# A change to a kernel

A Trainium2 kernel in raw Bass. Each change is traced through the code before it is run; then its result is given, and at the end why.

## The inputs

The reference program's inputs, by name, type and shape:

~~~text
L0_attn_x: float32 [8, 512, 128]
L0_attn_Wq: float32 [128, 128]
L0_attn_bq: float32 [128]
L0_attn_Wdown: float32 [128, 32]
L0_attn_bdown: float32 [32]
L0_attn_Wup: float32 [32, 256]
L0_attn_bup: float32 [256]
L0_attn_Wout: float32 [128, 128]
L0_attn_bout: float32 [128]
L0_ffn_ln1_weight: float32 [128]
L0_ffn_ln1_bias: float32 [128]
L0_ffn_ln2_weight: float32 [128]
L0_ffn_ln2_bias: float32 [128]
L0_ffn_qkv_weight: float32 [192, 128]
L0_ffn_proj_weight: float32 [128, 128]
L0_ffn_router_weight: float32 [128, 8]
L0_ffn_moe_w1: float32 [8, 128, 256]
L0_ffn_moe_w2: float32 [8, 256, 128]
~~~

## The kernel

This version passes the check below. Parts that the changes do not touch are left out, as marked.

~~~python
from contextlib import ExitStack
import numpy as np
import concourse.bass as bass
from concourse import mybir
F32 = mybir.dt.float32
BF16 = mybir.dt.bfloat16
U32 = mybir.dt.uint32
ALU = mybir.AluOpType
ACT = mybir.ActivationFunctionType
AX_X = mybir.AxisListType.X
P = 128
S, T, D = 8, 512, 128
TT = T // P
NT = S * TT
H, HD = 16, 8
LAT = 32
G, QH = 4, 4
GW = (QH + 2) * HD
QKV = G * GW
E, FF, TOPK = 8, 256, 2
FH = FF // P
CAP = int(np.ceil(S * T * TOPK / E * 1.25))
CT = CAP // P
SLOTS = E * CAP
HALVES = NT * E // P
EPS = 1e-5
SCALE = float(1.0 / np.sqrt(np.float32(HD)))
# ... lines 28 to 46 stand in the diff
    expert_d = nc.dram_tensor("expert_rows", (SLOTS + TOPK * CAP, D), F32, kind="Internal").ap()
    with ExitStack() as ctx:
        def sb(name, shape, dt=F32):
# ... lines 50 to 54 left out
        def room(of, at, *shape):
            n = int(np.prod(shape))
            names = [f"a{k}" for k in range(len(shape))]
            return of[:, at:at + n].rearrange(f"p ({' '.join(names)}) -> p {' '.join(names)}", **dict(zip(names, shape)))
        first = dict(identf=identf, ln1w=ln1w, wqkv=wqkv, ln1b=ln1b, wrouter=wrouter, ln2w=ln2w)
# ... lines 60 to 65 left out
        C = {n: sb("c_" + n, sizes[n], BF16 if n in ("tri", "allones", "earlier") else F32) for n in [*first, *later]}
# ... lines 67 to 71 left out
        xn_all = sb("xn_all", [P, TT, S, D])
        rows_all = sb("rows_all", [P, TT * S * ROW])
        block_q = room(rows_all, 0, TT, G, S, QH * HD)
        block_kv = sb("block_kv", [P, TT, S, ZQ - D])
        z2x = room(rows_all, 0, TT, S, ROW)
        xr = room(rows_all, 0, S, TT, D)
        qkv_h = sb("qkv_h", [P, 3, S, TT * D])
        q_all, k_all, v_all = (qkv_h[:, i] for i in range(3))
        prod = sb("prod", [P, 6 * H * H * HD])
        prodA, prodB, prodC = (room(prod, i * 2 * H * H * HD, 2, H * H * HD) for i in range(3))
        zeros = room(prodC[:, 1, :], 0, 1, ROW)
        score = sb("score", [P, 2, TT * H * H])
# ... lines 84 to 90 stand in the diff
        wx = room(flat, 0, 7, D)
        wpx = room(flat, 896, PQ)
        zT = room(flat, 2048, 2, S * P)
        bT = room(flat, 4096, S * P)
        block_out = room(flat, 5120, 2, S, D)
        less0, only0 = room(flat, 7168, P), room(flat, 7296, P)
        wqkv_s, router_s = room(flat, 7424, QKV), room(flat, 7616, E)
        spread2, spread2b, wprojT = room(flat, 7680, P), room(flat, 7808, P), room(flat, 7936, P)
        rlog = room(flat, 8064, NT, E)
        rtmp = room(flat, 8320, NT, E)
        xe = room(flat, 0, 2, CT, ROW)
        xeT = room(flat, 2 * CT * ROW, CAP)
        hT = room(flat, 2 * CT * ROW + CAP, FH, CAP)
        ye = room(flat, 2 * CT * ROW + 3 * CAP, 2, CT, D)
# ... lines 105 to 111 stand in the diff
        UNIT = S * (S + 1) // 2 * QH * HD
        def from_key(kind, par, t):
            at = (t * S - t * (t - 1) // 2) * QH * HD
            return room(prod, (2 * kind + par) * 2 * UNIT, 2, UNIT)[:, :, at:at + (S - t) * QH * HD]
# ... lines 116 to 122 stand in the diff
        onehot = room(flat, 2048, TOPK, NT, E)
        place = room(flat, 2560, NT, E)
        kept = room(flat, 2816, NT, E)
        placed = room(flat, 3072, TOPK, NT, E)
# ... lines 127 to 131 left out
        gate_e, to_e, none_e = sb("gate_e", [P, 2, CT]), sb("to_e", [P, 2, CT]), sb("none_e", [P, 2, CT])
        to_at = sb("to_at", [P, 2, CT], U32)
        tot16 = sb("tot16", [P, NT * E], BF16)
        mask16 = sb("mask16", [P, NT, E], BF16)
# ... lines 136 to 141 stand in the diff
            qk_prod qk_score s_max s_diff s_exp s_sum s_rsum v_placed pv_prod pv_ready unit_kept
            proj_ready h1_done proj_read spread2_done dev2_done off2_done z2_done row_of_logits
            route diff_done route_exp mask_done tot_ready tot_kept pos_ready index_done zero_done zero_out zero_rows scattered
            own qk_pair qk_summed row_diff row_exp pv_made pv_summed ao_done ao_ready aoT_done attn_ready attn_done
            part_ready part_kept told gate_known to_known
            tail_in tail_sum silu_done gate_done res_done""".split()
        W = {n: sem(n) for n in names}
# ... lines 149 to 153 left out
        def wait_past(eng, name, count):
            if count > 0:
                eng.wait_ge(W[name] if isinstance(name, str) else name, count)
        n_first, n_consts = 16 * len(first), 16 * len(later)
        chunks = [(i, min(T, CAP - i)) for i in range(0, CAP, T)]
        assert len(chunks) == 3
        PARTS = 3 + 3 * FH + 3
        def mrow(name, h, end=None):
            return mom[:, rows_of.index(name), h * S:(end or h + 1) * S]
        def turn_of(kind, h, g):
            k = TURNS.index((kind, h, g))
            return k + 1, bank[k % 2]
        def piece_of(kind, i, j):
# ... lines 167 to 172 stand in the diff
        def block_key(h, par, t):
# ... lines 174 to 189 stand in the diff
            return eng.tensor_tensor(dst.rearrange("p (h g d) -> p h g d", h=H, g=H),
                                     q_all[:, s, at].rearrange("p (h d) -> p h d", d=HD).unsqueeze(2).broadcast_to([P, H, H, HD]),
                                     k_all[:, s, at].rearrange("p (g d) -> p g d", d=HD).unsqueeze(1).broadcast_to([P, H, H, HD]), ALU.mult)
        def pv_product(eng, s, a):
            p = score[:, s % 2, a * H * H:(a + 1) * H * H].rearrange("p (h g) -> p h g", g=H)
            v = v_all[:, s, a * D:(a + 1) * D]
            if head_outside(s):
                return eng.tensor_tensor(value_buf[a].rearrange("p (h g d) -> p h g d", g=H, h=H),
                                         p.unsqueeze(3).broadcast_to([P, H, H, HD]),
                                         v.rearrange("p (g d) -> p g d", g=H).unsqueeze(1).broadcast_to([P, H, H, HD]), ALU.mult)
            return eng.tensor_tensor(value_buf[a].rearrange("p (h d g) -> p h d g", g=H, h=H),
# ... lines 201 to 203 left out
        def _(sp):
            def load_x(h):
                sp.dma_start(xn_all[:, h], x.rearrange("s (a p) d -> p a s d", p=P)[:, h]).then_inc(x_in[h], 16)
            load_x(0)
            for n, src in first.items():
                sp.dma_start(C[n][:], src).then_inc(W["first_in"], 16)
            for h in range(1, TT):
                load_x(h)
            for n, src in later.items():
                sp.dma_start(C[n][:], src).then_inc(W["consts_in"], 16)
            sp.wait_ge(W["zero_done"], 1)
            for k in range(CT):
                sp.dma_start(slots_d[k * E * P:(k + 1) * E * P, :].rearrange("(p a) d -> p a d", p=P),
                             zeros.broadcast_to([P, E, ROW])).then_inc(W["zero_out"], 16)
            for s in range(S):
                sp.dma_start(expert_d[1 + s * E * P:1 + (s + 1) * E * P, :].rearrange("(p a) d -> p a d", p=P),
                             zeros[:, :, 0:D].broadcast_to([P, E, D])).then_inc(W["zero_rows"], 16)
# ... lines 221 to 231 left out
            sp.wait_ge(W["piece_ready"], len(PIECES))
            load_rows(0)
            load_rows(1)
            sp.dma_start(xr, x.rearrange("s (a p) d -> p (s a) d", p=P).rearrange("p (s a) d -> p s a d", a=TT)).then_inc(W["tail_in"], 16)
# ... lines 236 to 241 left out
            for par in range(2):
                sp.wait_ge(ye_out[par], 16 * CT * (E // 2))
            for s in range(S):
                sp.dma_start(yg[:, s].rearrange("p a k d -> p a (k d)"),
                             expert_d[1 + s * T * TOPK:1 + (s + 1) * T * TOPK, :].rearrange("(a p k) d -> p a (k d)", p=P, k=TOPK)).then_inc(moe_in[s], 16)
            for s in range(S):
                sp.wait_ge(W["res_done"], s + 1)
                sp.dma_start(out[s].rearrange("(a p) d -> p a d", p=P), xr[:, s]).then_inc(y_out[s % 2], 16)
# ... lines 250 to 252 left out
        def _(dve):
# ... lines 254 to 273 left out
            def spreads(h, end, mean, dev, done):
                J = slice(h * S, end * S)
                dve.wait_ge(W["moments"], count["moments"])
                even, odd, mean, dev, dif, sq = stat[:, J, 1], stat[:, J, 4], *(mrow(n, h, end) for n in (mean, dev, "dif", "sq"))
                V.tensor_tensor(mean, even, odd, ALU.add)
                V.tensor_tensor(dif, even, odd, ALU.subtract)
                link("moments", V.tensor_tensor(sq, stat[:, J, 2], stat[:, J, 5], ALU.add))
                V.tensor_scalar(mean, mean, 0.5, None, ALU.mult)
                link("moments", V.tensor_tensor(dif, dif, dif, ALU.mult))
                V.scalar_tensor_tensor(dev, dif, float(D // 4), sq, ALU.mult, ALU.add).then_inc(W[done], 1)
            def scales(h, end, nth):
                dve.wait_ge(W["dev_done"], nth)
                at = rows_of.index("inv")
# ... lines 287 to 296 stand in the diff
                i.then_inc(W["zb_done"], 1)
            def normed(h):
                dve.wait_ge(W["zb_part"], h + 1)
                dve.wait_ge(W["zb_done"], h + 1)
                for s in range(S):
                    i = V.tensor_scalar(xn_all[:, h, s, :], xn_all[:, h, s, :], mrow("mean", h)[:, s:s + 1], mrow("inv", h)[:, s:s + 1],
                                        ALU.subtract, ALU.mult)
                i.then_inc(W["xn_done"], 1)
            def fold():
                dve.wait_ge(W["first_in"], n_first)
                V.tensor_scalar(keep[:], C["identf"][:, 0:1], -1.0, 1.0, ALU.mult, ALU.add)
                V.tensor_copy(only0[:, 0:1], C["ln1b"][:])
                V.tensor_scalar(less0, C["identf"][:], C["identf"][:, 0:1], None, ALU.subtract).then_inc(W["folds_made"], 1)
# ... lines 310 to 315 left out
            twice_normed(0)
# ... lines 317 to 319 left out
            spreads(1, TT, "mean", "spread", "spread_done")
            normed(0)
            scales(1, TT, 2)
            twice_normed(1)
            def scores_of_unit(u):
# ... lines 325 to 335 stand in the diff
            def values_of_unit(u):
                h, par = u // 2, u % 2
                dve.wait_ge(W["s_exp"], u + 1)
                wait_past(dve, "unit_kept", u - 1)
                V.tensor_reduce(ssum[par], sc2[par], AX_X, ALU.add).then_inc(W["s_sum"], 1)
                wait_past(dve, "pv_ready", u - 1)
                dve.wait_ge(W["v_placed"], h + 1)
                v = bank[VALUE_BANK][:, 0:S * G * HD].rearrange("p (s g d) -> p s g d", s=S, g=G)
                for t in range(S):
                    i = V.tensor_tensor(from_key(1, par, t).rearrange("p l (m d) -> p l m d", d=HD),
                                        sc2[par][:, :, t * QH:, t].unsqueeze(3).broadcast_to([P, 2, (S - t) * QH, HD]),
# ... lines 347 to 350 left out
            def keep_unit(u):
# ... lines 352 to 354 left out
                if u >= 4 and par == 0:
                    dve.wait_ge(W["turned"], turn_of("b", h - 2, 1)[0])
                for l in range(2):
                    at = (2 * par + l) * QH * HD
                    i = V.tensor_tensor(block_out[:, h % 2, :, at:at + QH * HD].rearrange("p s (q d) -> p s q d", d=HD),
                                        bank[SUM_BANK][:, l * S * QH * HD:(l + 1) * S * QH * HD].rearrange("p (s q d) -> p s q d", s=S, q=QH),
                                        ssum[par][:, l].rearrange("p (s q) -> p s q", s=S).unsqueeze(3).broadcast_to([P, S, QH, HD]), ALU.mult)
                i.then_inc(W["unit_kept"], 1)
            def step(ins):
                link("route", ins)
# ... lines 365 to 371 stand in the diff
                    dve.wait_ge(W["proj_ready"], 3 * h + j + 1)
                    i = V.tensor_tensor(xn_all[:, h, lo:hi, :], bank[b][:, 0:(hi - lo) * PQ].rearrange("p (s c) -> p s c", c=PQ)[:, :, 0:D],
                                        xn_all[:, h, lo:hi, :], ALU.add)
                i.then_inc(W["h1_done"], 1)
                dve.wait_ge(W["row_of_logits"], h + 1)
                for b, lo, hi in PROJ_GROUPS:
                    i = V.tensor_tensor(rlog[:, h * S + lo:h * S + hi], bank[b][:, 0:(hi - lo) * PQ].rearrange("p (s c) -> p s c", c=PQ)[:, :, D:],
                                        rlog[:, h * S + lo:h * S + hi], ALU.add)
# ... lines 380 to 384 left out
            def centred(h, end):
                J = slice(h * S, end * S)
                dve.wait_ge(W["router_kept"], 1)
                dve.wait_ge(W["proj_read"], end)
                step(V.tensor_tensor(rtmp[:, J], wide(mrow("mean2", h, end)), each(router[:, 0:E], (end - h) * S), ALU.mult))
                step(V.tensor_tensor(rtmp[:, J], rlog[:, J], rtmp[:, J], ALU.subtract))
            def choices(h, end, nth):
# ... lines 392 to 394 left out
                V.scalar_tensor_tensor(mrow("off2", h, end), mrow("mean2", h, end), -1.0, mrow("inv2", h, end), ALU.mult, ALU.mult).then_inc(W["off2_done"], 1)
                step(V.tensor_tensor(rtmp[:, J], rtmp[:, J], wide(mrow("inv2", h, end)), ALU.mult))
# ... lines 397 to 399 left out
                for k in range(TOPK):
                    hot = by_token(onehot[:, k], h, end)
                    top = mrow("dif" if k == 0 else "sq", h, end)
                    step(V.tensor_reduce(top, lg, AX_X, ALU.max))
                    step(V.tensor_tensor(t8, lg, wide(top), ALU.is_equal))
                    step(V.tensor_tensor(t8, t8, each(C["rev8"][:], n), ALU.mult))
                    step(V.tensor_reduce(t1, t8, AX_X, ALU.max))
                    if k == 0:
                        step(V.tensor_tensor(t8, t8, wide(t1), ALU.is_equal))
                        V.scalar_tensor_tensor(lg, t8, NEG, lg, ALU.mult, ALU.add)
                        step(V.tensor_copy(hot, apart(t8)))
                    else:
# ... lines 412 to 419 stand in the diff
                if u >= 4 and u % 2 == 0:
                    residual(u // 2 - 2)
# ... lines 422 to 429 stand in the diff
            spreads(0, TT - 1, "mean2", "dev2", "spread2_done")
            dve.wait_ge(W["spread2_done"], 1)
            centred(0, TT - 1)
# ... lines 433 to 436 left out
            spreads(TT - 1, TT, "mean2", "dev2", "spread2_done")
# ... lines 438 to 440 left out
            V.tensor_tensor(tmp1[:], mrow("sq", 0, TT), mrow("dif", 0, TT), ALU.subtract).then_inc(W["diff_done"], 1)
# ... lines 442 to 454 left out
            step(V.tensor_tensor(place, pos, each(ebase1[:], NT), ALU.add))
            step(V.scalar_tensor_tensor(kept, pos, float(CAP), place, ALU.is_lt, ALU.mult))
            step(V.tensor_tensor(flat_ne(placed), flat_ne(onehot), kept.rearrange("p n e -> p (n e)").unsqueeze(1).broadcast_to([P, TOPK, NT * E]), ALU.mult))
            step(V.tensor_reduce(slot[:], placed, AX_X, ALU.add))
            step(V.tensor_scalar(other[:], slot[:], 0.0, None, ALU.is_equal))
            step(V.scalar_tensor_tensor(placed[:, 0, 0:TOPK * NT // E].rearrange("p n e -> p (n e)").rearrange("p (k n) -> p k n", k=TOPK), dump, 1.0, other[:], ALU.add, ALU.mult))
            behind = placed[:, 0, 0:TOPK * NT // E].rearrange("p n e -> p (n e)").rearrange("p (k n) -> p k n", k=TOPK)
            V.scalar_tensor_tensor(scatter_at[:], slot[:], -1.0, behind, ALU.add, ALU.add).then_inc(W["index_done"], 1)
            def own(ins):
# ... lines 464 to 487 stand in the diff
                own(V.reciprocal(hsum[:, s % 2], hsum[:, s % 2]))
            def values(s, p):
                wait_past(dve, "pv_summed", len([i for i in PE_PV if i < s]))
                for a in (2 * p, 2 * p + 1):
                    m = pv_product(V, s, a)
                if s in PE_PV:
# ... lines 494 to 496 left out
                own(m)
                own(V.tensor_reduce(k_all[:, s, 2 * p * D:2 * (p + 1) * D], prodB_C[:, 2 * p:2 * p + 2].rearrange("p l (m g) -> p (l m) g", g=H), AX_X, ALU.add))
            def normalize(s):
                if s in PE_PV:
                    dve.wait_ge(W["pv_summed"], PE_PV.index(s) + 1)
                    src = bank[HEAD_BANK]
                else:
                    src = k_all[:, s]
# ... lines 505 to 517 stand in the diff
            pairs(0, 1)
            for s in range(S):
                differences(s)
# ... lines 521 to 526 left out
                if s - 1 in PE_PV:
# ... lines 528 to 537 left out
        def _(pe):
            M = nc.tensor
            def turn(kind, h, g, src):
                k, dst = turn_of(kind, h, g)
                wait_past(pe, "turn_kept", k - 2)
                for a in range(TT):
                    i = M.transpose(dst[:, a * P:(a + 1) * P], src[:, g * TT + a, :], C["identf"][:])
                i.then_inc(W["turned"], 1)
# ... lines 546 to 548 left out
            pe.wait_ge(W["scaled_made"], 1)
            M.matmul(bank[5][:, 0:QKV], less0, wqkv_s, start=True, stop=False)
            M.matmul(bank[5][:, 0:QKV], only0, C["wqkv"][:], start=False, stop=True)
# ... lines 552 to 563 stand in the diff
                    for i in range(2):
                        m = M.matmul(dst[:, i * ZQ:(i + 1) * ZQ], zT[:, h % 2, (2 * j + i) * P:(2 * j + i + 1) * P], wz[:], start=True, stop=True)
                    m.then_inc(W["piece_ready"], 1)
# ... lines 567 to 579 left out
            def turn_normed(h):
                pe.wait_ge(W["xn_done"], h + 1)
                for g in range(2):
# ... lines 583 to 588 stand in the diff
                for t in range(S):
                    i = M.matmul(total[:, :, t * QH:, :], C["identf"][:], from_key(1, par, t).rearrange("p l (m d) -> p l m d", d=HD),
                                 start=(t == 0), stop=(t == S - 1))
# ... lines 592 to 596 left out
            def project_block(h):
# ... lines 598 to 602 left out
                for b, lo, hi in PROJ_GROUPS:
                    pe.wait_ge(W["turn_kept"], turn_of("b", h, 0 if hi <= TT else 1)[0])
                    for s in range(lo, hi):
                        i = M.matmul(bank[b][:, (s - lo) * PQ:(s - lo + 1) * PQ], bT[:, s * P:(s + 1) * P], wpx, start=True, stop=True)
                    i.then_inc(W["proj_ready"], 1)
            def project_heads(s):
                pe.wait_ge(W["wx_kept"], 1)
                pe.wait_ge(W["turn_kept"], turn_of("x", TT - 1, s // TT)[0])
# ... lines 611 to 617 stand in the diff
                if u >= 2 and u % 2 == 0:
                    turn_block(u // 2 - 1)
# ... lines 620 to 624 left out
                if u in PX_AFTER:
                    project_heads(PX_AFTER[u])
# ... lines 627 to 640 left out
            def expert(e):
                par = e % 2
                def free(k):
                    if PARTS * e + k >= BANKS:
                        pe.wait_ge(W["part_kept"], PARTS * e + k - BANKS + 1)
# ... lines 646 to 659 left out
                for q in range(3):
                    dst = free(3 + 3 * FH + q)
                    pe.wait_ge(W["part_kept"], PARTS * e + 3 + 3 * (FH - 1) + q + 1)
                    for a in range(4 * q, min(4 * q + 4, CT)):
                        for f in range(FH):
                            i = M.matmul(dst[:, (a % 4) * P:(a % 4 + 1) * P], hT[:, f, a * P:(a + 1) * P],
# ... lines 666 to 674 stand in the diff
                i.then_inc(W["qk_summed"], 1)
            def sum_values(s):
                n = PE_PV.index(s)
                pe.wait_ge(W["pv_made"], n + 1)
                wait_past(pe, "ao_done", PE_PV[n - 1] + 1 if n else 0)
                for g in range(H):
                    i = M.matmul(bank[HEAD_BANK].rearrange("p (a h d) -> p a h d", a=TT, h=H), C["identf"][:],
                                 prodB_C.rearrange("p a (h g d) -> p g a h d", g=H, h=H)[:, g], start=(g == 0), stop=(g == H - 1))
                i.then_inc(W["pv_summed"], 1)
            def attention_out(s):
                pe.wait_ge(W["ao_done"], s + 1)
# ... lines 686 to 694 left out
            def tail_sum(s):
                wait_past(pe, "silu_done", s - BANKS + 1)
                dst = bank[s % BANKS].rearrange("p (a d) -> p a d", a=TT)
                M.matmul(dst, C["identf"][:], xn_all[:, :, s, :], start=True, stop=False)
# ... lines 699 to 701 left out
                i.then_inc(W["tail_sum"], 1)
            pe.wait_ge(W["h1_done"], TT)
# ... lines 704 to 718 stand in the diff
                project_heads(s)
            attention_out(2)
            pe.wait_ge(W["index_done"], 1)
            pe.wait_ge(W["piece_kept"], len(PIECES))
            for e in range(E):
                expert(e)
            attention_out(3)
# ... lines 726 to 731 stand in the diff
            sum_values(6)
            pe.wait_ge(W["part_kept"], PARTS * E)
            for s in range(S - 2):
                tail_sum(s)
            sum_values(7)
# ... lines 737 to 741 left out
        def _(act):
            A = nc.scalar
# ... lines 744 to 764 stand in the diff
                    A.copy(block_q[:, h, :, 2 * j:2 * j + 2, :].rearrange("p g a c -> p a g c"), two[:, :, 0:D].rearrange("p a (g c) -> p a g c", g=G))
                    A.copy(block_kv[:, h, 2 * j:2 * j + 2, :], two[:, :, D:]).then_inc(W["piece_kept"], 1)
            def keep_normed(h):
                for g in range(2):
                    k, src = turn_of("x", h, g)
                    act.wait_ge(W["turned"], k)
                    A.activation(v_all[:, g * TT:(g + 1) * TT, h * D:(h + 1) * D], src[:].rearrange("p (s d) -> p s d", s=TT), ACT.Identity,
                                 bias=C["identf"][:, 0:1], scale=keep[:]).then_inc(W["turn_kept"], 1)
# ... lines 773 to 776 left out
            def keep_heads(s):
                for a in range(TT):
                    k, src = piece_of("px", s, a)
# ... lines 780 to 793 stand in the diff
            def exponentials_of_unit(u):
                act.wait_ge(W["s_diff"], u + 1)
                A.activation(sc2[u % 2], sc2[u % 2], ACT.Exp, scale=SCALE).then_inc(W["s_exp"], 1)
            def second_roots(h, end, nth):
                act.wait_ge(W["spread2_done"], nth)
                A.activation(mrow("dev2", h, end), mrow("dev2", h, end), ACT.Sqrt, bias=eps[:, 0:1], scale=1.0 / D).then_inc(W["dev2_done"], 1)
            def rows_of_slots(h):
                act.wait_ge(W["off2_done"], 1 if h < TT - 1 else 2)
                act.wait_ge(W["qk_prod"], 2 * TT * S)
                for s in range(S):
                    i = A.activation(z2x[:, h, s, 2:2 + D], xn_all[:, h, s, :], ACT.Identity, bias=mrow("off2", h)[:, s:s + 1], scale=mrow("inv2", h)[:, s:s + 1])
                i.then_inc(W["z2_done"], 1)
            def first_roots(h, end, nth):
                act.wait_ge(W["spread_done"], nth)
                A.activation(mrow("dev_z", h, end), mrow("spread", h, end), ACT.Sqrt, bias=eps[:, 1:2], scale=(1.0 + EPS) / D)
                A.activation(mrow("dev", h, end), mrow("spread", h, end), ACT.Sqrt, bias=eps[:, 0:1], scale=1.0 / D).then_inc(W["dev_done"], 1)
            act.wait_ge(W["filled"], 2)
            first_roots(0, 1, 1)
            act.wait_ge(W["first_in"], n_first)
            A.activation(wqkv_s, C["wqkv"][:], ACT.Copy, scale=C["ln1w"][:])
            A.activation(router_s, C["wrouter"][:], ACT.Copy, scale=C["ln2w"][:]).then_inc(W["scaled_made"], 1)
            twice_normed(0)
            act.wait_ge(W["wz_ready"], 1)
            A.copy(wz[:, 0:D].rearrange("p (g c) -> p g c", g=G), bank[5][:, 0:QKV].rearrange("p (g c) -> p g c", g=G)[:, :, 0:QH * HD])
# ... lines 818 to 837 stand in the diff
            A.copy(m33[0:LAT, 0:1], C["bdown"][:]).then_inc(W["lat_kept"], 1)
            A.activation(spread2, C["identf"][:], ACT.Identity, bias=C["ln2w"][:], scale=0.0)
            A.activation(spread2b, C["identf"][:], ACT.Identity, bias=C["ln2b"][:], scale=0.0).then_inc(W["router_made"], 1)
# ... lines 841 to 852 left out
            for u in range(2 * TT):
                if 2 <= u + 1 < 2 * TT:
                    exponentials_of_unit(u + 1)
                if u >= 2 and u % 2 == 0:
# ... lines 857 to 862 stand in the diff
                    keep_heads(PX_AFTER[u])
            second_roots(0, TT - 1, 1)
# ... lines 865 to 874 left out
            def exponentials(s):
                act.wait_ge(W["row_diff"], s + 1)
                A.activation(score[:, s % 2, :], score[:, s % 2, :], ACT.Exp, scale=SCALE).then_inc(W["row_exp"], 1)
            def expert(e):
                par = e % 2
                wait_past(act, "part_ready", PARTS * e)
                for m, (at, n) in enumerate(chunks):
                    act.wait_ge(W["part_ready"], PARTS * e + m + 1)
                    A.activation(xeT[:, at:at + n], bank[m % BANKS][:, 0:n], ACT.Identity, bias=C["ln2b"][:], scale=C["ln2w"][:]).then_inc(W["part_kept"], 1)
                for f in range(FH):
                    for m, (at, n) in enumerate(chunks):
                        k = 3 + 3 * f + m
                        act.wait_ge(W["part_ready"], PARTS * e + k + 1)
                        A.activation(hT[:, f, at:at + n], bank[k % BANKS][:, 0:n], ACT.Gelu_apprx_tanh).then_inc(W["part_kept"], 1)
                act.wait_ge(W["gate_known"], e + 1)
                wait_past(act, ye_out[par], 16 * CT * (e // 2))
                for q in range(3):
                    k = 3 + 3 * FH + q
                    act.wait_ge(W["part_ready"], PARTS * e + k + 1)
                    for a in range(4 * q, min(4 * q + 4, CT)):
                        i = A.activation(ye[:, par, a, :], bank[k % BANKS][:, (a % 4) * D:(a % 4 + 1) * D], ACT.Copy, scale=gate_e[:, par, a:a + 1])
                    i.then_inc(W["part_kept"], 1)
            def keep_attention(s):
                act.wait_ge(W["ao_ready"], s + 1)
                wait_past(act, "attn_ready", s)
                A.copy(aoT[:], bank[OUT_BANK]).then_inc(W["aoT_done"], 1)
                act.wait_ge(W["attn_ready"], s + 1)
# ... lines 902 to 909 stand in the diff
            keep_heads(3)
            keep_attention(0)
# ... lines 912 to 933 left out
        @block.gpsimd
        def _(pool):
# ... lines 936 to 945 stand in the diff
                key_products(u)
            pool.wait_ge(W["zero_out"], 16 * CT)
# ... lines 948 to 955 left out
            def read_slots(e):
# ... lines 957 to 960 left out
                wait_past(pool, ye_out[par], 16 * CT * (e // 2))
                Q.tensor_tensor(gate_e[:, par], xe[:, par, :, 0], xe[:, par, :, ROW - 2], ALU.add).then_inc(W["gate_known"], 1)
                Q.tensor_tensor(to_e[:, par], xe[:, par, :, 1], xe[:, par, :, ROW - 1], ALU.add).then_inc(W["told"], 1)
# ... lines 964 to 966 left out
                Q.tensor_tensor(none_e[:, par], none_e[:, par], C["dump"][:, par * NT:par * NT + CT], ALU.mult).then_inc(W["to_known"], 1)
                pool.wait_ge(W["to_known"], 4 * e + 2)
                Q.tensor_tensor(to_e[:, par], to_e[:, par], none_e[:, par], ALU.add).then_inc(W["to_known"], 1)
# ... lines 970 to 980 left out
def kernel(L0_attn_x, L0_attn_Wq, L0_attn_bq, L0_attn_Wdown, L0_attn_bdown, L0_attn_Wup, L0_attn_bup, L0_attn_Wout,
# ... lines 982 to 988 left out
    own = np.ascontiguousarray
# ... lines 990 to 1003 left out
        earlier=own(np.kron(np.triu(np.ones((NT, NT), np.float32), 1), np.eye(E, dtype=np.float32))
                    .reshape(HALVES, P, NT * E).transpose(1, 0, 2)).reshape(P, -1).astype(bf16),
# ... lines 1006 to 1016 left out
~~~

## The check

Each version is built for the chip and then run in the instruction-level simulator with its race detector on. The run must end, and the outputs must be finite and agree with the reference within bounds. A version can fail by a data race, a semaphore race, a deadlock, NaN or inf, wrong values, a read of memory that it has not written, or a refusal by the build. The simulator fills memory that was never written with NaN and refuses most reads of bytes that still belong to an earlier tile. The race detector takes semaphore waits and drains, with what follows from them, as order. Queue order serves between TensorE's matmuls and transposes, except in the row-tile case below; on another engine it does not order a compute instruction's write after an earlier compute instruction's read, whatever the distance. It also counts as data races, when nothing orders them, two engines on one PSUM bank and 32-partition quadrant, reads included; two matmuls from different row tiles of one tiling mode into one bank and quadrant; and two Pool instructions in which different Q7 cores both read or both write the same 16 partitions, the cores being counted from each operand's start partition. A wait on an engine's compute instruction covers its earlier compute instructions. Most reads of SBUF or PSUM bytes last written under another tensor's name are refused, padding included.

## Change 1, to the kernel above

~~~diff
--- before.py
+++ after.py
@@ -28,19 +28,19 @@
 NEG = -3.0e38
 TURNS = [("z", h, g) for h in range(TT) for g in range(2)]
 TURNS += [(kind, h, g) for kind, h in (("x", 0), ("x", 1), ("b", 0), ("x", 2), ("x", 3), ("b", 1), ("b", 2), ("b", 3)) for g in range(2)]
-PIECES = [("qkv", h, j) for h in range(TT) for j in range(S // 2)] + [("px", s, a) for s in range(S) for a in range(TT)]
-PX_AFTER = {4: 0, 6: 1}
+PIECES = [("qkv", h, j) for h in range(TT) for j in reversed(range(S // 2))] + [("px", s, a) for s in range(S) for a in range(TT)]
+PX_AFTER = {3: 0, 5: 1}
 PIECE_BANK, VALUE_BANK, SUM_BANK = 2, 3, 4
 PROJ_GROUPS = [(5, 0, 3), (6, 3, 6), (7, 6, 8)]
 PQ = D + E
 ZQ = QKV + E
-PE_QK = [0, 1, 2, 3, 6, 7]
-PE_PV = [0, 1, 2, 6, 7]
+PE_QK = [(0, 0), (1, 0), (2, 0), (6, 0), (6, 1), (7, 0), (7, 1)]
+PE_PV = [0, 1, 2, 5, 6, 7]
 BANKS = 4
 SCORE_BANK, HEAD_BANK, OUT_BANK = 4, 6, 7
 ROW = D + 4
 FIRST, SECOND = slice(0, D + 2), slice(2, ROW)
-EXPONENTIAL_AFTER = {3: 4, 6: 5}
+EXPONENTIAL_AFTER = {1: 4, 4: 5}
 def build(nc, x, wq, bq, wdown, bdown, wupk, wupv, wout, bout, ln1w, ln1b, ln2w, ln2b,
           wqkv, wproj, wrouter, w1, w2, cos, sin, identf, ones1, tri, allones, rev8, ebase, dump, earlier, out):
     slots_d = nc.dram_tensor("slot_rows", (SLOTS + S * T * TOPK, ROW), F32, kind="Internal").ap()
@@ -84,7 +84,7 @@
         hmax = sb("hmax", [P, 2, TT * H])
         hsum = sb("hsum", [P, 2, TT * H])
         stat = sb("stat", [P, NT, 6])
-        rows_of = "mean spread dev dev_z inv inv_z off_z dif sq ratio mean2 dev2 inv2 off2".split()
+        rows_of = "mean spread dev dev_z inv inv_z off off_z dif sq ratio mean2 dev2 inv2 off2".split()
         mom = sb("mom", [P, len(rows_of), NT])
         flat = sb("flat", [P, 8 * CAP])
         zb = room(flat, 0, 2, S, D)
@@ -105,7 +105,6 @@
         w1_sb = room(flat, 2 * CT * ROW + 5 * CAP, 2, FF)
         w2_sb = room(flat, 2 * CT * ROW + 5 * CAP + 2 * FF, 2, FH, D)
         yg = room(flat, 0, S, TT, TOPK, D)
-        gb = room(flat, 2 * CT * ROW + 5 * CAP, 2, TT, D)
         aoT = sb("aoT", [P, T])
         prodB_C = room(prod, 2 * H * H * HD, 4, H * H * HD)
         value_buf = [prodB_C[:, a, :] for a in range(TT)]
@@ -116,7 +115,6 @@
         grid = 2 * S * S * QH
         sc = score[:].rearrange("p l m -> p (l m)")[:, 0:grid].rearrange("p (l m t) -> p l m t", l=2, t=S)
         sc2 = [score[:].rearrange("p l m -> p (l m)")[:, (1 + i) * grid:(2 + i) * grid].rearrange("p (l m t) -> p l m t", l=2, t=S) for i in range(2)]
-        smax = hmax[:, 0, :].rearrange("p (l m) -> p l m", l=2)
         ssum = [hsum[:, i, :].rearrange("p (l m) -> p l m", l=2) for i in range(2)]
         logit = sb("logit", [P, NT, E])
         best = sb("best", [P, TOPK, NT])
@@ -136,6 +134,7 @@
         scatter_at = sb("scatter_at", [P, TOPK, NT], U32)
         banks = ps("banks", [P, 8 * T])
         bank = [banks[:, i * T:(i + 1) * T] for i in range(8)]
+        smax = bank[VALUE_BANK][:, S * G * HD:S * G * HD + 2 * S * QH].rearrange("p (l m) -> p l m", l=2)
         names = """first_in consts_in filled folds_made scaled_made wz_ready wz_kept lat_ready lat_kept wx_ready wx_kept
             router_made turned_w_kept router_ready router_kept wpx_kept
             moments spread_done dev_done off_done zb_done zb_part xn_done turned turn_kept piece_ready piece_kept ratio_done
@@ -167,6 +166,8 @@
             k = PIECES.index((kind, i, j))
             return k + 1, bank[piece_bank(k)]
         def piece_bank(k):
+            if k < S:
+                return (PIECE_BANK, SUM_BANK)[k % 2]
             return PIECE_BANK + (k % 2 if k >= PIECES.index(("px", 2, 0)) else 0)
         def bank_free(k):
             return max([i + 1 for i in range(k) if piece_bank(i) == piece_bank(k)], default=0)
@@ -174,16 +175,16 @@
             return block_kv[:, h, t, 2 * par * 2 * HD:2 * (par + 1) * 2 * HD].rearrange("p (l w) -> p l w", l=2)[:, :, 0:HD]
         def block_value(h, par, t):
             return block_kv[:, h, t, 2 * par * 2 * HD:2 * (par + 1) * 2 * HD].rearrange("p (l w) -> p l w", l=2)[:, :, HD:]
-        def head_inside(s):
-            return s in PE_QK
+        def head_inside(s, a):
+            return (s, a // 2) in PE_QK
         def head_outside(s):
             return s in PE_PV
-        def columns(s):
+        def columns(s, a):
             return {(True, True): (0, True), (True, False): (1, False),
-                    (False, False): (3, True), (False, True): (4, False)}[head_inside(s), head_outside(s)]
+                    (False, False): (3, True), (False, True): (4, False)}[head_inside(s, a), head_outside(s)]
         def qk_product(eng, dst, s, a):
             at = slice(a * D, (a + 1) * D)
-            if head_inside(s):
+            if head_inside(s, a):
                 return eng.tensor_tensor(dst.rearrange("p (d h g) -> p d h g", h=H, g=H),
                                          q_all[:, s, at].rearrange("p (d h) -> p d h", d=HD).unsqueeze(3).broadcast_to([P, HD, H, H]),
                                          k_all[:, s, at].rearrange("p (d g) -> p d g", d=HD).unsqueeze(2).broadcast_to([P, HD, H, H]), ALU.mult)
@@ -287,10 +288,9 @@
                 J = slice(h * S, end * S)
                 link("moments", V.reciprocal(mom[:, at:at + 2, J], mom[:, at - 2:at, J]))
                 V.tensor_tensor(mrow("ratio", h, end), mrow("inv", h, end), mrow("dev_z", h, end), ALU.mult)
+                V.scalar_tensor_tensor(mrow("off", h, end), mrow("mean", h, end), -1.0, mrow("inv", h, end), ALU.mult, ALU.mult)
                 V.scalar_tensor_tensor(mrow("off_z", h, end), mrow("mean", h, end), -1.0, mrow("inv_z", h, end), ALU.mult, ALU.mult).then_inc(W["off_done"], 1)
             def twice_normed(h):
-                if h >= 2:
-                    dve.wait_ge(W["turned"], turn_of("z", h - 2, 1)[0])
                 for s in range(S // 2, S):
                     i = V.tensor_scalar(zb[:, h % 2, s, 1:], xn_all[:, h, s, 1:], mrow("mean", h)[:, s:s + 1], mrow("inv_z", h)[:, s:s + 1],
                                         ALU.subtract, ALU.mult)
@@ -325,11 +325,12 @@
                 par = u % 2
                 wait_past(dve, "s_diff", u)
                 wait_past(dve, "pv_prod", u - 1)
-                for t in range(S):
-                    dve.wait_ge(W["qk_prod"], S * u + t + 1)
+                for t in reversed(range(S)):
+                    dve.wait_ge(W["qk_prod"], S * u + S - t)
                     i = V.tensor_reduce(sc[:, :, t * QH:, t], from_key(0, par, t).rearrange("p l (m d) -> p l m d", d=HD), AX_X, ALU.add)
                 i.then_inc(W["qk_score"], 1)
                 dve.wait_ge(W["qk_score"], u + 1)
+                wait_past(dve, "v_placed", (u + 1) // 2)
                 V.tensor_reduce(smax, sc, AX_X, ALU.max).then_inc(W["s_max"], 1)
                 dve.wait_ge(W["s_max"], u + 1)
                 V.tensor_tensor(sc2[par], sc, smax.unsqueeze(3).broadcast_to([P, 2, S * QH, S]), ALU.subtract).then_inc(W["s_diff"], 1)
@@ -365,7 +366,7 @@
             by_token = lambda v, h, end: v.rearrange("p (s a) e -> p a s e", a=TT)[:, h:end]
             token_row = lambda v, h, end: v.rearrange("p (s a) -> p a s", a=TT)[:, h:end]
             def residual(h):
-                dve.wait_ge(W["piece_kept"], piece_of("qkv", h, S // 2 - 1)[0])
+                dve.wait_ge(W["piece_kept"], piece_of("qkv", h, 0)[0])
                 J = slice(h * S, (h + 1) * S)
                 V.tensor_tensor(rlog[:, J], block_kv[:, h, :, QKV - D:], mrow("ratio", h).unsqueeze(2).broadcast_to([P, S, E]), ALU.mult).then_inc(W["row_of_logits"], 1)
                 for j, (b, lo, hi) in enumerate(PROJ_GROUPS):
@@ -412,8 +413,6 @@
                         step(V.tensor_tensor(hot, apart(t8), apart(wide(t1)), ALU.is_equal))
                 V.tensor_tensor(by_token(mask16[:], h, end), by_token(onehot[:, 0], h, end), by_token(onehot[:, 1], h, end), ALU.add).then_inc(W["mask_done"], 1)
             scores_of_unit(0)
-            twice_normed(2)
-            twice_normed(3)
             for u in range(2 * TT):
                 if u + 1 < 2 * TT:
                     scores_of_unit(u + 1)
@@ -422,8 +421,6 @@
                 values_of_unit(u)
                 if u:
                     keep_unit(u - 1)
-                if 1 <= u < TT:
-                    normed(u)
             dve.wait_ge(W["consts_in"], n_consts)
             V.tensor_scalar(ebase1[:], C["ebase"][:], 1.0, None, ALU.add)
             residual(TT - 2)
@@ -464,24 +461,27 @@
                 link("own", ins)
             def pairs(s, p):
                 dve.wait_ge(W["piece_kept"], piece_of("px", s, 2 * p + 1)[0])
-                wait_past(dve, "qk_summed", 2 * len([i for i in PE_QK if i < s]) + (p if s in PE_QK else 0))
+                wait_past(dve, "qk_summed", len([i for i in PE_QK if i < (s, p)]))
                 wait_past(dve, "own", count["own"])
                 for i in range(2):
                     m = qk_product(V, prodA[:, i, :], s, 2 * p + i)
-                if s in PE_QK:
+                if (s, p) in PE_QK:
                     m.then_inc(W["qk_pair"], 1)
                     return
                 own(m)
                 own(V.tensor_reduce(score[:, s % 2, 2 * p * H * H:2 * (p + 1) * H * H], prodA.rearrange("p l (m d) -> p (l m) d", d=HD), AX_X, ALU.add))
             rows = lambda v: v.rearrange("p (m g) -> p m g", g=H)
             def differences(s):
-                if s in PE_QK:
-                    dve.wait_ge(W["qk_summed"], 2 * PE_QK.index(s) + 2)
-                    src = rows(banks[:, SCORE_BANK * T:SCORE_BANK * T + TT * H * H])
-                else:
-                    src = rows(score[:, s % 2])
-                own(V.tensor_reduce(hmax[:, s % 2], src, AX_X, ALU.max))
-                V.tensor_tensor(rows(score[:, s % 2]), src, hmax[:, s % 2].unsqueeze(2).broadcast_to([P, TT * H, H]), ALU.subtract).then_inc(W["row_diff"], 1)
+                kinds = [(s, p) in PE_QK for p in range(2)]
+                for lo, hi in ([(0, 2)] if kinds[0] == kinds[1] else [(0, 1), (1, 2)]):
+                    src, top = score[:, s % 2], hmax[:, s % 2, lo * 2 * H:hi * 2 * H]
+                    if kinds[lo]:
+                        dve.wait_ge(W["qk_summed"], PE_QK.index((s, hi - 1)) + 1)
+                        src = banks[:, SCORE_BANK * T:(SCORE_BANK + 2) * T]
+                    src = rows(src[:, lo * T:hi * T])
+                    own(V.tensor_reduce(top, src, AX_X, ALU.max))
+                    i = V.tensor_tensor(rows(score[:, s % 2, lo * T:hi * T]), src, top.unsqueeze(2).broadcast_to([P, (hi - lo) * 2 * H, H]), ALU.subtract)
+                i.then_inc(W["row_diff"], 1)
             def totals(s):
                 dve.wait_ge(W["row_exp"], s + 1)
                 own(V.tensor_reduce(hsum[:, s % 2], rows(score[:, s % 2]), AX_X, ALU.add))
@@ -505,13 +505,12 @@
                 V.tensor_tensor(k_all[:, s].rearrange("p (m d) -> p m d", d=HD), src.rearrange("p (m d) -> p m d", d=HD),
                                 hsum[:, s % 2].unsqueeze(2).broadcast_to([P, TT * H, HD]), ALU.mult).then_inc(W["ao_done"], 1)
             def gated(s):
-                par = s % 2
                 dve.wait_ge(W["silu_done"], s + 1)
                 dve.wait_ge(W["attn_done"], s + 1)
-                V.tensor_tensor(gb[:, par], gb[:, par], q_all[:, s, :].rearrange("p (a d) -> p a d", a=TT), ALU.mult).then_inc(W["gate_done"], 1)
+                V.tensor_tensor(v_all[:, s, :], v_all[:, s, :], q_all[:, s, :], ALU.mult).then_inc(W["gate_done"], 1)
                 dve.wait_ge(W["gate_done"], s + 1)
                 dve.wait_ge(W["tail_in"], 16)
-                V.tensor_tensor(xr[:, s], xr[:, s], gb[:, par], ALU.add).then_inc(W["res_done"], 1)
+                V.tensor_tensor(xr[:, s], xr[:, s], v_all[:, s, :].rearrange("p (a d) -> p a d", a=TT), ALU.add).then_inc(W["res_done"], 1)
             dve.wait_ge(W["zero_out"], 16 * CT)
             dve.wait_ge(W["zero_rows"], 16 * S)
             pairs(0, 0)
@@ -552,12 +551,12 @@
             M.matmul(bank[5][:, QKV:ZQ], less0, router_s, start=True, stop=True).then_inc(W["wz_ready"], 1)
             for h in range(TT):
                 pe.wait_ge(W["zb_part"], h + 1)
-                pe.wait_ge(W["zb_done"], h + 1)
+                pe.wait_ge(W["zb_done"], min(h + 1, 2))
                 for g in range(2):
                     turn("z", h, g, zb[:, h % 2])
                 if h == 0:
                     pe.wait_ge(W["wz_kept"], 1)
-                for j in range(S // 2):
+                for j in reversed(range(S // 2)):
                     k, dst = piece_of("qkv", h, j)
                     pe.wait_ge(W["turn_kept"], turn_of("z", h, j // 2)[0])
                     wait_past(pe, "piece_kept", bank_free(k - 1))
@@ -583,6 +582,7 @@
                     turn("x", h, g, xn_all[:, h])
             def value_sums(u):
                 par = u % 2
+                pe.wait_ge(W["piece_kept"], S)
                 pe.wait_ge(W["pv_prod"], u + 1)
                 wait_past(pe, "unit_kept", u)
                 total = bank[SUM_BANK].rearrange("p (l m d) -> p l m d", l=2, d=HD)
@@ -611,7 +611,7 @@
                 for a in range(TT):
                     k, dst = piece_of("px", s, a)
                     wait_past(pe, "piece_kept", bank_free(k - 1))
-                    first = columns(s)[0]
+                    first = columns(s, a)[0]
                     M.matmul(dst[:, 0:3 * D], v_all[:, s, a * D:(a + 1) * D], wx[:, first:first + 3, :].rearrange("p b d -> p (b d)"),
                              start=True, stop=True).then_inc(W["piece_ready"], 1)
             for u in range(2 * TT):
@@ -666,9 +666,9 @@
                                          w2_sb[:, par, f, :], start=(f == 0), stop=(f == FH - 1))
                     i.then_inc(W["part_ready"], 1)
             def sum_scores(s, p):
-                n = PE_QK.index(s)
-                wait_past(pe, "row_diff", PE_QK[n - 1] + 1 if n else 0)
-                pe.wait_ge(W["qk_pair"], 2 * n + p + 1)
+                n = PE_QK.index((s, p))
+                wait_past(pe, "row_diff", max([i + 1 for i, q in PE_QK[:n] if q == p], default=0))
+                pe.wait_ge(W["qk_pair"], n + 1)
                 for d in range(HD):
                     i = M.matmul(bank[SCORE_BANK + p].rearrange("p (a m) -> p a m", a=2), C["identf"][:], prodA[:, :, d * H * H:(d + 1) * H * H],
                                  start=(d == 0), stop=(d == HD - 1))
@@ -704,15 +704,13 @@
             pe.wait_ge(W["proj_read"], TT)
             pe.wait_ge(W["unit_kept"], 2 * TT)
             sum_scores(0, 0)
-            sum_scores(0, 1)
+            project_heads(2)
             sum_scores(1, 0)
-            project_heads(2)
-            sum_scores(1, 1)
             for s in range(2):
                 sum_values(s)
-                sum_scores(s + 2, 0)
+                if s == 0:
+                    sum_scores(2, 0)
                 project_heads(s + 3)
-                sum_scores(s + 2, 1)
                 attention_out(s)
             sum_values(2)
             for s in range(5, S):
@@ -726,6 +724,7 @@
             sum_scores(6, 0)
             sum_scores(6, 1)
             attention_out(4)
+            sum_values(5)
             sum_scores(7, 0)
             sum_scores(7, 1)
             attention_out(5)
@@ -744,21 +743,27 @@
             def twice_normed(h):
                 act.wait_ge(W["off_done"], min(h, 1) + 1)
                 if h >= 2:
-                    act.wait_ge(W["turned"], turn_of("z", h - 2, 0)[0])
-                for s in range(S // 2):
+                    act.wait_ge(W["turned"], turn_of("z", h - 2, 1)[0])
+                for s in range(S // 2 if h < 2 else S):
                     i = A.activation(zb[:, h % 2, s, 1:], xn_all[:, h, s, 1:], ACT.Identity, bias=mrow("off_z", h)[:, s:s + 1], scale=mrow("inv_z", h)[:, s:s + 1])
                 i.then_inc(W["zb_part"], 1)
+            def normed(h):
+                act.wait_ge(W["zb_part"], h + 1)
+                wait_past(act, "zb_done", min(h + 1, 2))
+                for s in range(S):
+                    i = A.activation(xn_all[:, h, s, :], xn_all[:, h, s, :], ACT.Identity, bias=mrow("off", h)[:, s:s + 1], scale=mrow("inv", h)[:, s:s + 1])
+                i.then_inc(W["xn_done"], 1)
             def keep_turned(kind, h, g, dst):
                 k, src = turn_of(kind, h, g)
                 act.wait_ge(W["turned"], k)
                 A.copy(dst[:, g * T:(g + 1) * T], src[:]).then_inc(W["turn_kept"], 1)
             def keep_z(h):
                 if h >= 2:
-                    act.wait_ge(W["piece_ready"], piece_of("qkv", h - 2, S // 2 - 1)[0])
+                    act.wait_ge(W["piece_ready"], piece_of("qkv", h - 2, 0)[0])
                 for g in range(2):
                     keep_turned("z", h, g, zT[:, h % 2])
-            def keep_qkv(h):
-                for j in range(S // 2):
+            def keep_qkv(h, pieces):
+                for j in pieces:
                     k, src = piece_of("qkv", h, j)
                     act.wait_ge(W["piece_ready"], k)
                     two = src[:, 0:2 * ZQ].rearrange("p (a c) -> p a c", a=2)
@@ -780,14 +785,14 @@
                     act.wait_ge(W["piece_ready"], k)
                     at = slice(a * D, (a + 1) * D)
                     three = src[:, 0:3 * D].rearrange("p (b d) -> p b d", d=D)
-                    if columns(s)[1]:
+                    if columns(s, a)[1]:
                         A.copy(qkv_h[:, 0:2, s, at], three[:, 1:3])
                         i = A.copy(qkv_h[:, 2, s, at], three[:, 0])
                     else:
                         i = A.copy(qkv_h[:, :, s, at], three)
                     i.then_inc(W["piece_kept"], 1)
             def place_values(h):
-                act.wait_ge(W["piece_kept"], piece_of("qkv", h, S // 2 - 1)[0])
+                act.wait_ge(W["piece_kept"], piece_of("qkv", h, 0)[0])
                 wait_past(act, "pv_prod", 2 * h)
                 A.copy(bank[VALUE_BANK][:, 0:S * G * HD].rearrange("p (s g d) -> p s g d", s=S, g=G),
                        block_kv[:, h, :, 0:QKV - D].rearrange("p s (g w) -> p s g w", g=G)[:, :, :, HD:]).then_inc(W["v_placed"], 1)
@@ -818,20 +823,22 @@
             A.copy(wz[:, D:QKV].rearrange("p (g c) -> p g c", g=G), bank[5][:, 0:QKV].rearrange("p (g c) -> p g c", g=G)[:, :, QH * HD:])
             A.copy(wz[:, QKV:], bank[5][:, QKV:ZQ]).then_inc(W["wz_kept"], 1)
             keep_z(0)
-            keep_qkv(0)
+            keep_qkv(0, (3, 2))
+            first_roots(1, TT, 2)
+            keep_qkv(0, (1, 0))
             place_values(0)
-            first_roots(1, TT, 2)
             twice_normed(1)
             keep_z(1)
             twice_normed(2)
-            keep_qkv(1)
+            keep_qkv(1, (3, 2, 1, 0))
             exponentials_of_unit(0)
+            normed(1)
             keep_z(2)
             twice_normed(3)
-            keep_qkv(2)
+            keep_qkv(2, (3, 2, 1, 0))
+            exponentials_of_unit(1)
             keep_z(3)
-            keep_qkv(3)
-            exponentials_of_unit(1)
+            keep_qkv(3, (3, 2, 1, 0))
             act.wait_ge(W["consts_in"], n_consts)
             act.wait_ge(W["lat_ready"], 1)
             A.copy(m33[0:LAT, 1:], bank[5][0:LAT, 1:D])
@@ -857,6 +864,8 @@
                     keep_block(u // 2 - 1)
                 if u < TT:
                     keep_normed(u)
+                if u in (0, 1):
+                    normed(u + 2)
                 if u % 2 == 1 and u + 1 < 2 * TT:
                     place_values((u + 1) // 2)
                 if u in PX_AFTER:
@@ -902,8 +911,8 @@
                 A.copy(q_all[:, s, :], bank[OUT_BANK]).then_inc(W["attn_done"], 1)
             def gates(s):
                 act.wait_ge(W["tail_sum"], s + 1)
-                wait_past(act, "res_done", s - 1)
-                A.activation(gb[:, s % 2], bank[s % BANKS].rearrange("p (a d) -> p a d", a=TT), ACT.Silu).then_inc(W["silu_done"], 1)
+                act.wait_ge(W["ao_done"], s + 1)
+                A.activation(v_all[:, s, :], bank[s % BANKS], ACT.Silu).then_inc(W["silu_done"], 1)
             exponentials(0)
             keep_heads(2)
             exponentials(1)
@@ -936,10 +945,10 @@
             Q = nc.gpsimd
             def key_products(u):
                 h, par = u // 2, u % 2
-                pool.wait_ge(W["piece_kept"], piece_of("qkv", h, S // 2 - 1)[0])
                 wait_past(pool, "qk_score", u - 1)
                 q = block_q[:, h, 2 * par:2 * par + 2].rearrange("p l s (q d) -> p l (s q) d", d=HD)
-                for t in range(S):
+                for t in reversed(range(S)):
+                    pool.wait_ge(W["piece_kept"], piece_of("qkv", h, t // 2)[0])
                     Q.tensor_tensor(from_key(0, par, t).rearrange("p l (m d) -> p l m d", d=HD), q[:, :, t * QH:],
                                     block_key(h, par, t).unsqueeze(2).broadcast_to([P, 2, (S - t) * QH, HD]), ALU.mult).then_inc(W["qk_prod"], 1)
             for u in range(2 * TT):
~~~

### Trace

1. Hunks in order.
- `PIECES` reverses j; `PX_AFTER` {3:0, 5:1}; `PE_QK` holds (s,p) pairs; 5 joins `PE_PV`; `EXPONENTIAL_AFTER` {1:4, 4:5}.
- `mom` gains row `off`; `gb` removed.
- `smax` moves from SBUF `hmax` to PSUM bank 3 (`VALUE_BANK`), columns 8·4·8 = 256 to 320.
- `piece_bank`: k<8 alternates banks 2 and 4 (`SUM_BANK`).
- `head_inside`, `columns`, `qk_product` depend on a.
- DVE: `scales` writes `off`; `twice_normed` loses its `turned` wait; `scores_of_unit` reverses t and waits `v_placed`; `residual` waits piece j=0; `twice_normed(2,3)` and `normed(1..3)` leave DVE.
- DVE tail: `pairs`, `differences` per half; `gated` uses `v_all`.
- PE: `zb_done` capped at 2; pieces reversed; `value_sums` waits `piece_kept>=8`; `sum_scores` recounted; tail order; `sum_values(5)`.
- ACT: full `twice_normed` for h>=2, new `normed`, `keep_qkv(h, pieces)`, new order, `gates` into `v_all`.
- Pool: `key_products` reversed, one wait per t.

2. Piece numbers. `piece_of("qkv",h,j)` = 4h+(3−j)+1, so j=0 gives 4h+4, the last of block h; `residual`, `keep_z`, `place_values` therefore still wait for the whole block. In `key_products`, trip t reads key t and queries s>=t, which lie in pieces j>=t//2; t=7 waits 4h+1, t=3 waits 4h+3, t=0 waits 4h+4, and the reversed order has kept all higher j by then. `qk_prod` for t is S·u+S−t, the value DVE waits. The counts agree.

3. Banks 2 and 4. Indices 0..7 use 2,4,2,4,2,4,2,4. `bank_free` gives 0,0,1,2,…,6; index 8 (bank 2) gets 7, index 9 gets 9. Does `value_sums(0)` write bank 4 while ACT still copies index 7? `pe.wait_ge(W["piece_kept"], S)` closes it.

4. `smax` operands. The reduce writes fp32 to PSUM; the subtract has one PSUM tensor input (`smax`) and one SBUF input (`sc`). Both are legal for VectorE. Shape [P,2,32] matches 2·S·QH = 64 columns. The reduce writes it before `s_max` lets the subtract read.

5. Who else touches bank 3 during the unit loop? ACT `place_values(h)` writes columns 0:256 after `piece_kept>=4h+4` and `wait_past(act,"pv_prod",2*h)`. The Trainium skill, PSUM — Partial Sum Buffer, states that two engines collide on one bank and quadrant even at disjoint columns, so every pair must be ordered.
DVE order: scores(0); u=0: scores(1), values(0); u=1: scores(2), values(1); u=2: scores(3), values(2); and so on.
The new wait is `v_placed >= (u+1)//2`: u=0→0, 1→1, 2→1, 3→2, 4→2, 5→3, 6→3, 7→4.
- `place_values(1)` waits `pv_prod>=2`, raised in values(1), which follows scores(2); covered. scores(3) waits `v_placed>=2`; covered. values(2) waits `v_placed>=h+1=2`.
- `place_values(2)`: `pv_prod>=4` from values(3), after scores(4); scores(5) waits 3. `place_values(3)`: `pv_prod>=6`, scores(7) waits 4. All ordered.
- u=0 is different: `wait_past(dve,"v_placed",0)` emits nothing, and `wait_past(act,"pv_prod",0)` emits nothing.

6. Follow u=0. DVE's `V.tensor_reduce(smax, sc, …max)` in scores(0) is preceded by: `qk_prod>=8` (Pool, after `piece_kept>=4`, the last copy of `keep_qkv(0,(1,0))`), `qk_score>=1`, and earlier DVE waits. Could an earlier wait cover `place_values(0)`? ACT order: `keep_qkv(0,(3,2))`, `first_roots(1,TT,2)`, `keep_qkv(0,(1,0))`, `place_values(0)`, `twice_normed(1)`. DVE's printed waits before scores(0): `normed(0)` waits `zb_part>=1` (ACT `twice_normed(0)`, early); `scales(1,TT,2)` waits `dev_done>=2`, raised by `first_roots(1,TT,2)`. In the passing order that call stood after `place_values(0)` and would have covered it; the diff moves it ahead of it. DVE `twice_normed(1)` has no wait. So nothing puts `place_values(0)` before the `smax` write.
The other direction: `place_values(0)` waits only `piece_kept>=4`. ACT's earlier waits on DVE, among them `filled>=2`, `spread_done>=2` and `off_done>=1` and, through PE, `zb_done>=1`, are all raised before scores(0). ACT's first wait on scores(0) is `s_diff>=1` in `exponentials_of_unit(0)`, later in its queue.
Both accesses hang on `piece_kept>=4` and on nothing that relates them. The ACT write of bank 3 columns 0:256 and the DVE write and read of columns 256:320 cover all four quadrants: two engines, one bank, no order. This is a data race by the check's rule. Lines 317 to 319 are left out; they stand before `scales(1,TT,2)`, and a wait there on `place_values(0)` would now close a cycle (`first_roots` aside, nothing printed suggests one), so the finding rests on the printed lines.

7. Is a deadlock met before that point? PE h=0 needs `zb_part>=1`, `zb_done>=1`, `wz_kept`; ACT `keep_z(0)` needs `turned`; pieces 1 and 2 need `turn_kept>=2`; `first_roots(1)` needs `spread_done>=2`, which DVE raises before `normed(0)` without ACT help beyond the first roots. Pieces 3 and 4 need `piece_kept` 1 and 2. Pool then runs unit 0, DVE passes `dev_done>=2` and reaches scores(0). The racing pair is reached.

8. ACT `twice_normed` and `normed`. `zb_done` now rises only twice (h=0,1), matching `min(h+1,2)` on PE and ACT. For h>=2 ACT writes all eight s of `zb[:,h%2]` after `turned>=turn("z",h−2,1)`, both transposes of the old contents. `off` is written ahead of the instruction that raises `off_done`; ACT's wait `off_done>=2` in `twice_normed(1)` covers it. `normed(h)` overwrites `xn_all[:,h]` after `zb_part>=h+1` orders ACT's own reads, and `zb_done` orders DVE's. `xn_done`: DVE raises 1; ACT `normed(1)` follows `zb_done>=2`, raised after `normed(0)`, so the counts are unambiguous. `scales` reads `mom[at-2:at]` = `dev`,`dev_z`; the inserted row lies after `inv_z` and shifts nothing there.

9. Tail. `columns`: (True,True)→0, (False,True)→4 with 4+3 = 7 blocks of `wx`, in range. For s=0, p=0 goes through bank 4 and p=1 through `score`; `differences` splits into halves of T = 2·H·H = 512 columns and `top` of 32 rows; `own` on the second reduce follows the first subtract. `pairs(0,1)` waits `qk_summed>=1` before rewriting `prodA`. `sum_scores(6,0)` waits `row_diff>=3`, (6,1) waits 0, but queue order after (6,0) gives it that wait. `PX_AFTER` at 3 and 5: `project_heads(0)` needs turn ("x",3,0), which needs `xn_done>=4` from `normed(3)` at u=1; the calls of `turn_normed` (lines 620 to 624) are left out. `gates` writes `v_all[:,s]` after `ao_done>=s+1`, which follows `values(s)`, its reader. The uses of `EXPONENTIAL_AFTER` and the DVE tail order (lines 521 to 537, 912 to 933) are left out, so a tail deadlock cannot be traced.

10. Weighing. Space is no issue: `mom` grows 128 bytes per partition. The unordered pair on bank 3, `place_values(0)` against the `smax` reduce of `scores_of_unit(0)`, lacks an order on every schedule and comes in the first unit, ahead of any possible tail deadlock or wrong value. The forecast is a data race on PSUM bank 3.

Verdict before the run: it fails with a data race (chance of passing: 7 in 100).

### Result

The version failed with a data race.

~~~text
PsumBankConflict: PSUM bank conflict (core 0): DVE WRITE(banks) and the earlier Activation WRITE(banks) both use PSUM bank 3, partitions 0-31, and nothing orders them: the earlier instruction is Activation instruction #24 and engine DVE is only synchronized with Activation instructions through #23.
Prior Instruction I-2408 : ACT TensorCopy wait:S[piece_kept]>=4 out=[dt.float32@banks_set+1536:[[4096, 128], [1, 256]]] in=[dt.float32@block_kv_set+8:[[2304, 128], [72, 8], [16, 4], [1, 8]]]  update:S[v_placed]++1
Current Instruction I-305 : DVE TensorReduce wait:S[qk_score]>=1 out=[dt.float32@banks_set+1792:[[4096, 128], [1, 64]]] in=[dt.float32@score_set:[[2048, 128], [8, 64], [1, 8]]] op=AluOpType.max axis=AxisListType.X  update:S[s_max]++1
~~~

## Trying a fix

Step 6 found it: ACT's TensorCopy of `place_values(0)` (#24) and DVE's `smax` reduce of `scores_of_unit(0)` meet on bank 3, because `wait_past(dve, "v_placed", (u + 1) // 2)` emits nothing at u=0. A repair must make that count 1 there; u=2 must stay at 1, since `place_values(1)` waits for `values_of_unit(1)`, behind `scores_of_unit(2)`.

~~~diff
--- before.py
+++ after.py
@@ -331,5 +331,5 @@
                 i.then_inc(W["qk_score"], 1)
                 dve.wait_ge(W["qk_score"], u + 1)
-                wait_past(dve, "v_placed", (u + 1) // 2)
+                wait_past(dve, "v_placed", max(1, (u + 1) // 2))
                 V.tensor_reduce(smax, sc, AX_X, ALU.max).then_inc(W["s_max"], 1)
                 dve.wait_ge(W["s_max"], u + 1)
~~~

Counts become 1, 1, 1, 2, 2, 3, 3, 4, so each `smax` write follows the latest placement that can have started. No cycle arises at u=0: `place_values(0)` needs four kept pieces, and `first_roots(1, TT, 2)` ahead of it needs only spreads that DVE issues earlier. The later placements wait for `pv_prod`, behind the preceding `smax` use. The remaining risk is a fault hidden in the rearranged tail, whose DVE and ACT orders are partly left out. Chance of passing: 80 in 100.

The patched version passed the check.

The run confirms that ordering the first `smax` write after `place_values(0)` ends the reported race, and the simulator reached no second fault; the patched version was not run on a chip. This is a cure: counts for u = 1 to 7 are unchanged. It is not the only possible one, as "must" in the try suggests: with `first_roots(1, TT, 2)` back behind `place_values(0)`, `dev_done>=2` would order the pair again. It gives up only the forbidden overlap of that placement with the first maximum, while the `sc` reductions stay ahead of the wait. No printed place shows the same slip. Because lines are left out, the forecast's tail risk was a guess.

## Why change 1 failed

The deciding rule is in the Trainium skill, PSUM — Partial Sum Buffer: two engines on one bank and quadrant collide even at disjoint columns. Before the change `smax` lay in SBUF, and DVE's reads of the value bank in `values_of_unit` stood behind `dve.wait_ge(W["v_placed"], h + 1)`.

A chip is exposed too: if the two writes overlap in time, the same page gives `PSUM_COLLISION` and mostly dropped writes; whether they overlap was not tested.

The trace in hindsight. Steps 5 and 6 decided it and hold: step 5 found the zero count at u = 0, and step 6 showed that moving `first_roots(1, TT, 2)` removed the cover through `dev_done>=2`.

Step 5 took the increment of `pv_prod` from left-out lines of `values_of_unit`. Step 6 rested on the left-out lines before `spreads(1, TT, ...)` holding no covering wait, which the message bears out. Step 9 left `turn_normed`, `EXPONENTIAL_AFTER` and the tail order untraced. The patched version differs in one wait alone, so the simulator met no tail deadlock or wrong value beyond the bounds there.

To carry over. When a scratch tensor moves into spare columns of a PSUM bank that another engine reads or writes, evaluate the guarding wait at the first trip, since `wait_past` with count 0 emits nothing. Check also whether a reordering in the same change removed an earlier wait that covered that trip.
